# Position-table loads moved to the Activation DMA queue, and the expert-weight and input waits moved into the width branches of the PE program

A Trainium2 kernel in raw Bass, reviewed for correctness before it was run.

## The reference

~~~python
import numpy as np
import jax
import jax.numpy as jnp
def _softmax(x, axis=-1):
    return jax.nn.softmax(x, axis=axis)
def _gelu(x):
    return jax.nn.gelu(x, approximate=True)
def _silu(x):
    return jax.nn.silu(x)
def _sigmoid(x):
    return jax.nn.sigmoid(x)
def _layernorm(x, axis=-1, eps=1e-05):
    m = jnp.mean(x, axis=axis, keepdims=True)
    v = jnp.var(x, axis=axis, keepdims=True)
    return (x - m) / jnp.sqrt(v + eps)
def _scatter_add(tgt, idx, src, axis=0):
    return tgt.at[idx].add(src)
def _segment_sum(src, seg, n):
    return jax.ops.segment_sum(src, seg, n)
kernel_name = 'mk_vit_tower_d1_tok_img1024_r4_2e0b2f'
def setup_inputs(seed: int=0):
    np.random.seed(seed)
    _w = jnp.asarray
    def _rec_inputs():
        import jax
        import jax.numpy as jnp
        _rk = jax.random.key(seed)
        x = -0.00016672 + 0.999947 * jax.random.normal(jax.random.fold_in(_rk, 1), (16, 3, 96, 96), jnp.float32)
        return x
    x = _rec_inputs()
    def _L0_tok_setup():
        import jax, jax.numpy as jnp
        import numpy as np
        B, C, H, Wd = (64, 3, 96, 96)
        PH, PW, D = (16, 16, 256)
        PATCH_DIM = C * PH * PW
        N_TOK = H // PH * (Wd // PW)
        key = jax.random.key(seed)
        k1, k2, k3, k4, k5 = jax.random.split(key, 5)
        x = jax.random.normal(k1, (B, C, H, Wd), dtype=jnp.float32)
        W = jax.random.normal(k2, (D, PATCH_DIM), dtype=jnp.float32) * PATCH_DIM ** (-0.5)
        b = jax.random.normal(k3, (D,), dtype=jnp.float32) * 0.02
        cls_token = jax.random.normal(k4, (1, 1, D), dtype=jnp.float32)
        pos_embedding = jax.random.normal(k5, (1, N_TOK + 1, D), dtype=jnp.float32) * 0.02
        return {'x': x, 'W': W, 'b': b, 'cls_token': cls_token, 'pos_embedding': pos_embedding}
    _L0_tok_all = _L0_tok_setup()
    _L0_tok_in = {k: v for k, v in _L0_tok_all.items() if k in ('W', 'b', 'cls_token', 'pos_embedding')}
    del _L0_tok_all
    def _L0_attn_setup():
        import jax, jax.numpy as jnp
        import numpy as np
        B, S, DIN, DIM = (1, 1024, 256, 256)
        NH, NKV = (16, 4)
        HD = DIM // NH
        GS = NH // NKV
        key = jax.random.key(seed)
        ks = jax.random.split(key, 5)
        def w(k, shape, fan_in):
            return jax.random.normal(k, shape, jnp.float32) * fan_in ** (-0.5)
        return {'x': jax.random.normal(ks[0], (B, S, DIN), jnp.float32), 'wq': w(ks[1], (DIM, DIN), DIN), 'wk': w(ks[2], (NKV * HD, DIN), DIN), 'wv': w(ks[3], (NKV * HD, DIN), DIN), 'wo': w(ks[4], (DIM, DIM), DIM)}
    _L0_attn_all = _L0_attn_setup()
    _L0_attn_in = {k: v for k, v in _L0_attn_all.items() if k in ('wq', 'wk', 'wv', 'wo')}
    del _L0_attn_all
    def _L0_ffn_setup():
        import jax, jax.numpy as jnp
        import numpy as np
        NUM_EXPERTS = 8
        NUM_SELECTED = 2
        EXPERT_CAPACITY = 128
        NUM_GROUPS = 8
        def _routing(xg, w_router):
            G, T, H = xg.shape
            logits = jnp.einsum('gth,he->gte', xg, w_router)
            probs = jax.nn.softmax(logits, axis=-1)
            _gate, idx = jax.lax.top_k(probs, NUM_SELECTED)
            idx_kt = jnp.swapaxes(idx, 1, 2).reshape(G, -1)
            expert_mask = jax.nn.one_hot(idx_kt, NUM_EXPERTS, dtype=jnp.int32)
            priority = jnp.cumsum(expert_mask, axis=1) * expert_mask - 1
            priority = priority.reshape(G, NUM_SELECTED, T, NUM_EXPERTS)
            priority = jnp.swapaxes(priority, 1, 2).max(axis=2)
            dispatch = jax.nn.one_hot(priority, EXPERT_CAPACITY, dtype=xg.dtype)
            combine = probs[..., None] * dispatch
            return (dispatch, combine)
        key = jax.random.key(seed)
        k1, k2, k3, k4 = jax.random.split(key, 4)
        B, S, H, F = (8, 512, 256, 1024)
        return {'x': jax.random.normal(k1, (B, S, H), jnp.float32), 'w_router': jax.random.normal(k2, (H, NUM_EXPERTS), jnp.float32) * 0.02, 'wi': jax.random.normal(k3, (NUM_EXPERTS, H, F), jnp.float32) * 0.02, 'wo': jax.random.normal(k4, (NUM_EXPERTS, F, H), jnp.float32) * 0.02}
    _L0_ffn_all = _L0_ffn_setup()
    _L0_ffn_in = {k: v for k, v in _L0_ffn_all.items() if k in ('w_router', 'wi', 'wo')}
    del _L0_ffn_all
    return {'x': x, 'L0_tok_W': _L0_tok_in['W'], 'L0_tok_b': _L0_tok_in['b'], 'L0_tok_cls_token': _L0_tok_in['cls_token'], 'L0_tok_pos_embedding': _L0_tok_in['pos_embedding'], 'L0_attn_wq': _L0_attn_in['wq'], 'L0_attn_wk': _L0_attn_in['wk'], 'L0_attn_wv': _L0_attn_in['wv'], 'L0_attn_wo': _L0_attn_in['wo'], 'L0_ffn_w_router': _L0_ffn_in['w_router'], 'L0_ffn_wi': _L0_ffn_in['wi'], 'L0_ffn_wo': _L0_ffn_in['wo']}
def reference(x, L0_tok_W, L0_tok_b, L0_tok_cls_token, L0_tok_pos_embedding, L0_attn_wq, L0_attn_wk, L0_attn_wv, L0_attn_wo, L0_ffn_w_router, L0_ffn_wi, L0_ffn_wo):
    import jax
    import jax.numpy as jnp
    def _L0_tok_ref(x, W, b, cls_token, pos_embedding):
        import jax, jax.numpy as jnp
        import numpy as np
        B, C, H, Wd = (64, 3, 96, 96)
        PH, PW, D = (16, 16, 256)
        PATCH_DIM = C * PH * PW
        N_TOK = H // PH * (Wd // PW)
        Bc = x.shape[0]
        nh, nw = (H // PH, Wd // PW)
        patches = x.reshape(Bc, C, nh, PH, nw, PW)
        patches = patches.transpose(0, 2, 4, 1, 3, 5).reshape(Bc, nh * nw, PATCH_DIM)
        tokens = jnp.einsum('bnp,dp->bnd', patches, W) + b
        cls = jnp.broadcast_to(cls_token, (Bc, 1, D))
        tokens = jnp.concatenate([cls, tokens], axis=1)
        return tokens + pos_embedding
    def _L0_attn_ref(x, wq, wk, wv, wo):
        import jax, jax.numpy as jnp
        import numpy as np
        B, S, DIN, DIM = (1, 1024, 256, 256)
        NH, NKV = (16, 4)
        HD = DIM // NH
        GS = NH // NKV
        b, s, _ = x.shape
        q = (x @ wq.T).reshape(b, s, NKV, GS, HD)
        k = (x @ wk.T).reshape(b, s, NKV, HD)
        v = (x @ wv.T).reshape(b, s, NKV, HD)
        scale = jnp.asarray(HD ** 0.5, x.dtype)
        att = jnp.einsum('bsgmd,btgd->bgmst', q, k) / scale
        causal = jnp.triu(jnp.ones((s, s), bool), 1)
        att = jnp.where(causal, -jnp.inf, att)
        att = jax.nn.softmax(att, axis=-1)
        ctx = jnp.einsum('bgmst,btgd->bsgmd', att, v).reshape(b, s, DIM)
        return ctx @ wo.T
    def _L0_ffn_ref(x, w_router, wi, wo):
        import jax, jax.numpy as jnp
        import numpy as np
        NUM_EXPERTS = 8
        NUM_SELECTED = 2
        EXPERT_CAPACITY = 128
        NUM_GROUPS = 8
        def _routing(xg, w_router):
            G, T, H = xg.shape
            logits = jnp.einsum('gth,he->gte', xg, w_router)
            probs = jax.nn.softmax(logits, axis=-1)
            _gate, idx = jax.lax.top_k(probs, NUM_SELECTED)
            idx_kt = jnp.swapaxes(idx, 1, 2).reshape(G, -1)
            expert_mask = jax.nn.one_hot(idx_kt, NUM_EXPERTS, dtype=jnp.int32)
            priority = jnp.cumsum(expert_mask, axis=1) * expert_mask - 1
            priority = priority.reshape(G, NUM_SELECTED, T, NUM_EXPERTS)
            priority = jnp.swapaxes(priority, 1, 2).max(axis=2)
            dispatch = jax.nn.one_hot(priority, EXPERT_CAPACITY, dtype=xg.dtype)
            combine = probs[..., None] * dispatch
            return (dispatch, combine)
        B, S, H = x.shape
        T = B * S // NUM_GROUPS
        xg = x.reshape(NUM_GROUPS, T, H)
        dispatch, combine = _routing(xg, w_router)
        expert_in = jnp.einsum('gth,gtec->gech', xg, dispatch)
        h = jax.nn.gelu(jnp.einsum('gech,ehf->gecf', expert_in, wi))
        expert_out = jnp.einsum('gecf,efh->gech', h, wo)
        out = jnp.einsum('gech,gtec->gth', expert_out, combine)
        return out.reshape(B, S, H)
    h = _L0_tok_ref(x, L0_tok_W, L0_tok_b, L0_tok_cls_token, L0_tok_pos_embedding)
    h = h + _L0_attn_ref(_layernorm(h, axis=-1), L0_attn_wq, L0_attn_wk, L0_attn_wv, L0_attn_wo)
    h = h + _L0_ffn_ref(_layernorm(h, axis=-1), L0_ffn_w_router, L0_ffn_wi, L0_ffn_wo)
    return h
_drawn_inputs = setup_inputs
def setup_inputs(seed=0):
    import zlib
    import numpy as np
    out = dict(_drawn_inputs(seed))
    spreads = {}
    factors = {'L0_tok_pos_embedding': 2.708, 'L0_ffn_w_router': 2.749}
    for name, (base, spread) in spreads.items():
        noise = np.random.default_rng([zlib.crc32(name.encode()), seed]).standard_normal(out[name].shape)
        drawn = base * np.exp(spread * noise) if base else spread * noise
        out[name] = jnp.asarray(drawn.astype(out[name].dtype))
    for name, factor in factors.items():
        out[name] = (out[name] * factor).astype(out[name].dtype)
    return out
~~~

## The kernel before

This version passed the check below.

Parts that the change does not touch are left out, as marked.

~~~python
from contextlib import ExitStack
import numpy as np
import concourse.bass as bass
from concourse import mybir
F32 = mybir.dt.float32
BF16 = mybir.dt.bfloat16
I32 = mybir.dt.int32
U32 = mybir.dt.uint32
ALU = mybir.AluOpType
ACT = mybir.ActivationFunctionType
AX = mybir.AxisListType
P = 128
B, C, IMG, PATCH, D = 16, 3, 96, 16, 256
GRID = IMG // PATCH
S = GRID * GRID + 1
SP = S + 2
N = B * S
NC = -(-N // P)
LAST = N - (NC - 1) * P
KP = C * PATCH * PATCH // P
KD = D // P
NKV, GS, HD = 4, 4, 16
GT = NKV * S
MS = 2 * S
GV = NKV * (HD + 1)
IG = 2
NG = B // IG
BH = B // 2
HALF = N // 2
E, F, TOPK = 8, 1024, 2
FC = F // P
CAP = 224
CR = CAP // 2
WIDTHS = (128, 152, 192, CAP)
BLOCKS = -(-N // CAP)
EROWS = -(-BLOCKS * CAP // 64) * 64
EPS = 1e-5
NEG = -1e30
def most_tiles_over():
    best = np.zeros(N * TOPK + 1, int)
    for _ in range(E):
        nxt = best.copy()
        for extra in range(1, BLOCKS):
            need = CAP * extra + 1
            nxt[need:] = np.maximum(nxt[need:], best[:-need] + extra)
        best = nxt
    return int(best[-1])
OVER = most_tiles_over()
OVER += OVER % 2
T_END = E + OVER
ROWS = E * EROWS + (OVER + 1) * CAP
DW = D + 16
EXTRA = {
# ... lines 54 to 66 left out
CHUNK_BANK = [7, 7, 0, 1, 7]
C_IDENT = 0
C_AMASK = C_IDENT + P
C_GMASK = C_AMASK + GT
C_VMASK = C_GMASK + NKV
C_UPPER = C_VMASK + 2 * NKV
C_EXPERT = C_UPPER + P
C_BASE = C_EXPERT + E
C_LIMIT = C_BASE + E
C_TILE = C_LIMIT + BLOCKS - 1
C_WIDTH = C_TILE + OVER
C_END = C_WIDTH + len(WIDTHS) - 1
def constants():
# ... lines 80 to 89 left out
    c[:, C_BASE:C_BASE + E] = np.arange(E)[None] * EROWS
    c[:, C_LIMIT:C_LIMIT + BLOCKS - 1] = np.arange(1, BLOCKS)[None] * CAP
    c[:, C_TILE:C_TILE + OVER] = np.arange(OVER)[None]
    c[:, C_WIDTH:C_END] = WIDTHS[:-1]
# ... lines 94 to 108 left out
def vit_block(nc, patches, w_tok, embeddings, wq, wk, wv, wo, w_router, wi, w2, consts, pos_rows, out):
    ctx = ExitStack()
    with ctx:
        def sb(name, shape, dt=F32):
            return ctx.enter_context(nc.sbuf_tensor(name, shape, dt))
        def sem(name):
            return ctx.enter_context(nc.semaphore(name))
        rows = nc.dram_tensor("rows", [ROWS, DW], F32, kind="Internal").ap()
        patches_sb = sb("patches_sb", [P, KP, N])
        w_tok_sb = sb("w_tok_sb", [P, KP, D])
        pos_rows_sb = sb("pos_rows_sb", [3 * SP, N + 2])
        pos_rows_bf = sb("pos_rows_bf", [3 * SP, N], BF16)
        pos_sb = sb("pos_sb", [3 * SP, D])
        pos_bf = sb("pos_bf", [3 * SP, D], BF16)
        pos_part = sb("pos_part", [3 * SP, D], BF16)
# ... lines 124 to 182 left out
        width_of = sb("width_of", [1, E], I32)
        wi_sb = sb("wi_sb", [P, 2, KD, F])
        w2_sb = sb("w2_sb", [P, 2, FC, D])
        x_sb = sb("x_sb", [CR, 2, 2, DW])
        to = sb("to", [CR, 2, 2], I32)
        row_gate = sb("row_gate", [CR, 2])
        x_T = sb("x_T", [P, KD, CAP])
        hidT = sb("hidT", [P, FC, CAP])
        yT = sb("yT", [P, KD, CAP])
        y_sb = sb("y_sb", [CR, 2, D])
        ident = cst[:, C_IDENT:C_IDENT + P]
        ps = ctx.enter_context(nc.psum_tensor("ps", [P, 8, 512], F32))
        UP, DOWN, XT, YO = 0, 4, 6, 7
        pos_in = sem("pos_in")
        patch_in = [sem(f"patch_in{k}") for k in range(KP)]
        pos_ready = sem("pos_ready")
        const_in = sem("const_in")
        attn_in = sem("attn_in")
        wi_in = [sem(f"wi_in{i}") for i in range(2)]
        w2_in = [sem(f"w2_in{i}") for i in range(2)]
        cleared = sem("cleared")
        rows_ready = sem("rows_ready")
        const_ready = sem("const_ready")
        tok_done = sem("tok_done")
        h_ready = sem("h_ready")
        stats_ready = sem("stats_ready")
        root_ready = sem("root_ready")
        xn_ready = sem("xn_ready")
        xnT_done = sem("xnT_done")
        xnT_ready = sem("xnT_ready")
        twice_ready = sem("twice_ready")
        q_done = sem("q_done")
        q_ready = sem("q_ready")
        k_done = sem("k_done")
        k_ready = sem("k_ready")
        v_done = sem("v_done")
        v_ready = sem("v_ready")
        s_done = sem("s_done")
        top_ready = sem("top_ready")
        shifted = sem("shifted")
        p_ready = sem("p_ready")
        pT_done = sem("pT_done")
        pT_ready = sem("pT_ready")
        c_done = sem("c_done")
        rsum_ready = sem("rsum_ready")
        ctxn_ready = sem("ctxn_ready")
        cT_done = sem("cT_done")
        ctxT_ready = sem("ctxT_ready")
        wo_done = sem("wo_done")
        stats2_ready = sem("stats2_ready")
        root2_ready = sem("root2_ready")
        xn2_ready = sem("xn2_ready")
        h2_ready = sem("h2_ready")
        h2T_done = sem("h2T_done")
        h2T_ready = sem("h2T_ready")
        colsum_done = sem("colsum_done")
        logits_done = sem("logits_done")
        norm_ready = sem("norm_ready")
        neg_ready = sem("neg_ready")
        ex_ready = sem("ex_ready")
        both_ready = sem("both_ready")
        rank_done = sem("rank_done")
        place_ready = sem("place_ready")
        slots_ready = sem("slots_ready")
        over_ready = sem("over_ready")
        width_ready = sem("width_ready")
        over_cleared = sem("over_cleared")
        scattered = sem("scattered")
        x_in = [sem(f"x_in{i}") for i in range(2)]
        gates_ready = sem("gates_ready")
        to_ready = sem("to_ready")
        xT_done = sem("xT_done")
        xT_ready = sem("xT_ready")
        up_done = sem("up_done")
        hid_ready = sem("hid_ready")
        down_done = sem("down_done")
        yT_ready = sem("yT_ready")
        yo_done = sem("yo_done")
        y_ready = sem("y_ready")
        y_out = sem("y_out")
        gate_ready = sem("gate_ready")
        out_begun = sem("out_begun")
        step = sem("step")
        pool_step = sem("pool_step")
        block = ctx.enter_context(nc.Block())
        def over(eng):
            eng.wait_ge(over_ready, 1)
            return eng.value_load(over_any[0:1, 0:1], min_val=0, max_val=OVER) > 0
        @block.sync
        def _(sp):
            for k in range(KP):
                sp.dma_start(w_tok_sb[:, k, :], w_tok[:, k, :]).then_inc(patch_in[k], 16)
                sp.dma_start(patches_sb[:, k, :], patches[:, k, :]).then_inc(patch_in[k], 16)
                if k == KP // 2:
                    sp.dma_start(pos_sb[:, :], embeddings).then_inc(pos_in, 16)
                    sp.dma_start(pos_rows_sb[:, :], pos_rows).then_inc(pos_in, 16)
            sp.dma_start(cst[:, :], consts).then_inc(const_in, 16)
            for i in range(2):
                sp.dma_start(wk_sb[:, :, i, :], wk).then_inc(attn_in, 16)
            sp.dma_start(wq_sb[:, :, :, :], wq).then_inc(attn_in, 16)
            sp.dma_start(wv_sb[:, :, :], wv).then_inc(attn_in, 16)
            sp.dma_start(wo_sb[:, :, :], wo).then_inc(attn_in, 16)
            sp.dma_start(wr_sb[:, :, :], w_router.rearrange("(k p) e -> p k e", p=P)).then_inc(attn_in, 16)
            def clear(blocks, ready):
                sp.dma_start(blocks.rearrange("n (p r) d -> p n (r d)", r=2),
                             spare[:, :, :].rearrange("p r d -> p (r d)").unsqueeze(1)
                             .to_broadcast([CR, blocks.shape[0], 2 * DW])).then_inc(ready, 16)
            expert_rows = rows[0:E * EROWS, :].rearrange("(e m) d -> e m d", e=E)
            sp.wait_ge(cleared, 1)
            clear(expert_rows[:, 0:CAP, :], rows_ready)
            def load_wi(e, i):
                sp.dma_start(wi_sb[:, i, :, :],
                             wi[bass.ds(e, 1), :, :].rearrange("a (k p) f -> p (a k) f", p=P)
                             ).then_inc(wi_in[i], 16)
            def load_w2(e, i):
                sp.dma_start(w2_sb[:, i, :, :].rearrange("p k d -> p (k d)"),
                             w2[bass.ds(e, 1), :, :].rearrange("a (p k) d -> p (a k d)", p=P)
                             ).then_inc(w2_in[i], 16)
            def load_x(row, i):
                sp.dma_start(x_sb[:, i, :, :], rows[bass.ds(row, CAP), :].rearrange("(p r) d -> p r d", r=2)
                             ).then_inc(x_in[i], 16)
            def load_tile(t, i, row, e):
                sp.wait_ge(up_done, FC // 2 * (t - 1))
                load_wi(e, i)
                sp.wait_ge(xT_done, t - 1)
                sp.wait_ge(to_ready, t - 1)
                load_x(row, i)
                sp.wait_ge(down_done, t - 1)
                load_w2(e, i)
            for i in range(2):
                load_wi(i, i)
                load_w2(i, i)
            sp.dma_start(out[N:N + CAP, :].rearrange("(p r) d -> p r d", r=2), spare[:, :, 0:D]).then_inc(out_begun, 16)
            for c in range(NC):
                n = rows_of(c)
                sp.wait_ge(h2_ready, c + 1)
                sp.dma_start(out[c * P:c * P + n, :], h[0:n, c, :]).then_inc(out_begun, 16)
            sp.wait_ge(scattered, 16 * TOPK * NC)
            for i in range(2):
                load_x(i * EROWS, i)
            with sp.Fori(1, E // 2) as k:
                for i in range(2):
                    t = 2 * k + i
                    load_tile(t, i, t * EROWS, t)
            with sp.If(over(sp)):
                for j in range(1, BLOCKS):
                    clear(expert_rows[:, j * CAP:(j + 1) * CAP, :], over_cleared)
                clear(rows[E * EROWS:ROWS, :].rearrange("(n m) d -> n m d", m=CAP), over_cleared)
                sp.wait_ge(scattered, 2 * 16 * TOPK * NC)
                with sp.Fori(E // 2, T_END // 2) as k:
                    for i in range(2):
                        t = 2 * k + i
                        e = sp.value_load(over_tab[0:1, 0, bass.ds(t - E, 1)], min_val=0, max_val=E - 1)
                        row = sp.value_load(over_tab[0:1, 1, bass.ds(t - E, 1)], min_val=0, max_val=ROWS - CAP)
                        load_tile(t, i, row, e)
                sp.wait_ge(y_out, 32 * T_END)
            sp.wait_ge(y_out, 32 * E)
        @block.gpsimd
        def _(pool):
            steps = [0]
            def chain(ins):
                steps[0] += 1
                ins.then_inc(pool_step, 1)
                pool.wait_ge(pool_step, steps[0])
            chain(pool.memset(spare[:, :, :], 0.0))
            pool.iota(spare[:, :, D:D + 1].bitcast(I32), [[1, 2], [0, 1]], base=N,
                      channel_multiplier=2).then_inc(cleared, 1)
            chain(pool.memset(xr[:, :, :, D:DW], 0.0))
            pool.iota(xr[:, :, :, D:D + 1].bitcast(I32), [[P, NC], [0, TOPK], [0, 1]], base=0,
                      channel_multiplier=1).then_inc(rows_ready, 1)
            chain(pool.memset(half[:, :], -0.5))
            def root_of(c, wanted, ready):
                n = rows_of(c)
                pool.wait_ge(wanted, c + 1)
                pool.tensor_tensor(root[0:n, c:c + 1], var[0:n, c, 0:1], half[0:n, :], ALU.pow).then_inc(ready, 1)
# ... lines 358 to 377 left out
            scatter(3)
            scatter(4)
            def results(t, i):
                pool.wait_ge(y_ready, t + 1)
                if not (isinstance(t, int) and t == 0):
                    pool.wait_ge(y_out, 32 * t)
                pool.nop(nofuse=True)
                for r in range(2):
                    pool.indirect_dma_start(
                        out=out, out_offset=bass.IndirectOffsetOnAxis(ap=to[:, i, r:r + 1], axis=0),
                        in_=y_sb[:, r, :], in_offset=None, compute_op=ALU.add).then_inc(y_out, 16)
            pool.wait_ge(out_begun, 16 * (NC + 1))
            results(0, 0)
            with pool.Fori(1, E // 2) as k:
                results(2 * k - 1, 1)
                results(2 * k, 0)
            results(E - 1, 1)
            with pool.If(over(pool)):
                pool.wait_ge(over_cleared, 16 * BLOCKS)
                for c in range(NC):
                    scatter(c)
                with pool.Fori(E // 2, T_END // 2) as k:
                    results(2 * k, 0)
                    results(2 * k + 1, 1)
        @block.scalar
        def _(act):
            def first_rows(c):
                n = rows_of(c)
                act.wait_ge(tok_done, c + 1)
                act.activation(h[0:n, c, :], ps[0:n, c, 0:D], ACT.Copy).then_inc(h_ready, 1)
            def first_T(c):
                n = rows_of(c)
                act.wait_ge(xnT_done, c + 1)
                act.activation(xnT[:, :, c * P:c * P + n],
                               ps[:, 5 + c % 2, 0:KD * n].rearrange("p (k n) -> p k n", k=KD),
                               ACT.Copy).then_inc(xnT_ready, 1)
            def keys(j):
                act.wait_ge(k_done, j + 1)
                for g in range(NKV):
                    act.activation(kbd[:, BH * j:BH * j + BH, g, :],
                                   ps[:, 3 * j, 0:HALF].rearrange("p (b t) -> p b t", t=S), ACT.Copy,
                                   scale=cst[:, C_GMASK + g:C_GMASK + g + 1]).then_inc(k_ready, 1)
            def queries(j):
                for m in range(2):
                    act.wait_ge(q_done, 2 * j + m + 1)
                    act.activation(qT[:, BH * j:BH * j + BH, m, :],
                                   ps[:, (1, 4)[j] + m, 0:HALF].rearrange("p (b s) -> p b s", s=S),
                                   ACT.Copy).then_inc(q_ready, 1)
            def exps(i):
                act.wait_ge(shifted, i + 1)
                act.activation(prob[:, i % 2, :, :, :], prob[:, i % 2, :, :, :], ACT.Exp,
                               scale=HD ** -0.5).then_inc(p_ready, 1)
            def probs_out(i):
                for b in range(IG):
                    act.wait_ge(pT_done, 2 * i + b + 1)
                    act.activation(probT[:, b, :], ps[0:MS, 4 + b, 0:4 * MS], ACT.Copy).then_inc(pT_ready, 1)
            def context_out(i):
                act.wait_ge(cT_done, i + 1)
                act.activation(
                    ctxT[:, :, i * IG * S:(i + 1) * IG * S].rearrange("p m (b s) -> p b m s", s=S),
                    ps[:, 6, IG * 2 * GV:IG * 2 * GV + IG * MS].rearrange("p (b m s) -> p b m s", b=IG, m=2),
                    ACT.Copy).then_inc(ctxT_ready, 1)
            def extra(i, at):
                for stage, c in EXTRA.get((i, at), ()):
                    n = rows_of(c)
                    bank = CHUNK_BANK[c]
                    if stage == "X":
                        act.wait_ge(h2T_done, c + 1)
                        act.activation(xnT[:, :, c * P:c * P + n],
                                       ps[:, bank, D:D + KD * n].rearrange("p (k n) -> p k n", k=KD),
                                       ACT.Copy).then_inc(h2T_ready, 1)
                    if stage == "R":
                        act.wait_ge(neg_ready, c + 1)
                        act.activation(ex[0:n, c, :], best[0:n, c, :], ACT.Exp, bias=neg_top[0:n, c:c + 1],
                                       scale=rstd[0:n, c:c + 1], accum_out=den[0:n, c:c + 1]).then_inc(ex_ready, 1)
                        act.wait_ge(norm_ready, c + 1)
                        act.activation(xr[0:n, c, :, 0:D], h[0:n, c, :].unsqueeze(1).to_broadcast([n, TOPK, D]),
                                       ACT.Identity, bias=shift_n[0:n, c:c + 1],
                                       scale=rstd[0:n, c:c + 1]).then_inc(xn2_ready, 1)
            first_rows(0)
            first_rows(1)
            first_rows(2)
            first_rows(3)
            first_T(0)
            first_T(1)
            first_T(2)
            first_rows(4)
            act.wait_ge(const_in, 16)
            keys(0)
            queries(0)
            first_T(3)
            first_T(4)
            exps(0)
            keys(1)
            queries(1)
            probs_out(0)
            exps(1)
            for i in range(NG):
                extra(i, "a")
                if i + 1 < NG:
                    probs_out(i + 1)
                context_out(i)
                if i + 2 < NG:
                    exps(i + 2)
                extra(i, "b")
            def hidden(t):
                for q in range(FC // 2):
                    act.wait_ge(up_done, FC // 2 * t + q + 1)
                    act.activation(hidT[:, 2 * q:2 * q + 2, :],
                                   ps[:, UP + q, 0:2 * CAP].rearrange("p (k n) -> p k n", k=2),
                                   ACT.Gelu_apprx_tanh).then_inc(hid_ready, 1)
            with act.Fori(0, E) as t:
                hidden(t)
            with act.If(over(act)):
                with act.Fori(E, T_END) as t:
                    hidden(t)
        @block.vector
        def _(dve):
            steps = [0]
            def chain(ins):
                dve.wait_ge(step, counted(ins))
            def counted(ins):
                steps[0] += 1
                ins.then_inc(step, 1)
                return steps[0]
            dve.memset(ps[:, UP:UP + FC // 2, HALF:2 * CAP], 0.0).then_inc(const_ready, 1)
            dve.memset(ones_bf[:, :], 1.0).then_inc(const_ready, 1)
            dve.memset(mean_of[:, :], 1.0 / D).then_inc(const_ready, 1)
            dve.wait_ge(pos_in, 32)
            chain(dve.tensor_copy(pos_part[:, :], pos_sb[:, :]))
            chain(dve.scalar_tensor_tensor(pos_sb[:, :], pos_part[:, :], pos_rows_sb[:, N:N + 1], pos_sb[:, :],
                                           ALU.mult, ALU.add))
            chain(dve.tensor_copy(pos_part[:, :], pos_sb[:, :]))
            dve.scalar_tensor_tensor(pos_bf[:, :], pos_part[:, :], pos_rows_sb[:, N + 1:N + 2], pos_sb[:, :],
                                     ALU.mult, ALU.add).then_inc(pos_ready, 1)
            dve.tensor_copy(pos_rows_bf[:, :], pos_rows_sb[:, 0:N]).then_inc(pos_ready, 1)
            var_at = {}
            def moments(c, ready):
                n = rows_of(c)
                chain(dve.bn_stats(stats[0:n, c, :], h[0:n, c, :]))
                chain(dve.bn_aggr(mv[0:n, c, :], stats[0:n, c, :]))
                dve.tensor_scalar(var[0:n, c, 0:1], mv[0:n, c, 1:2], EPS, None, ALU.add).then_inc(ready, 1)
                var_at[c] = counted(dve.tensor_scalar(var[0:n, c, 1:2], mv[0:n, c, 1:2], EPS, -0.5,
                                                      ALU.add, ALU.mult))
            def normalise(c, wanted, dst, src, ready):
                n = rows_of(c)
                r, w = root[0:n, c:c + 1], newton[0:n, c:c + 1]
                dve.wait_ge(wanted, c + 1)
                dve.wait_ge(step, steps[0])
                chain(dve.tensor_scalar(w, r, var[0:n, c, 1:2], r, ALU.mult, ALU.mult))
                chain(dve.tensor_scalar(rstd[0:n, c:c + 1], w, 1.5, r, ALU.add, ALU.mult))
                dve.tensor_scalar(dst, src, mv[0:n, c, 0:1], rstd[0:n, c:c + 1],
                                  ALU.subtract, ALU.mult).then_inc(ready, 1)
            def doubled(j):
                for i in range(2):
                    dve.tensor_copy(
                        twice[:, :, BH * j:BH * j + BH, i, :],
                        xnT[:, :, j * HALF:(j + 1) * HALF].rearrange("p k (b s) -> p k b s", s=S)
                    ).then_inc(twice_ready, 1)
# ... lines 537 to 672 left out
            chain(dve.tensor_tensor(o_block[:, :], j_of, o_block[:, :], ALU.subtract))
            chain(dve.tensor_scalar(o_block[:, :], o_block[:, :], 1.0, float(CAP), ALU.add, ALU.mult))
            chain(dve.scalar_tensor_tensor(o_row[:, :], o_expert[:, :], float(EROWS), o_block[:, :],
                                           ALU.mult, ALU.add))
# ... lines 677 to 679 left out
            def rows_T(t):
                dve.wait_ge(xT_done, t + 1)
                dve.tensor_copy(x_T[:, :, :],
                                ps[:, XT, 0:KD * CAP].rearrange("p (k n) -> p k n", k=KD)).then_inc(xT_ready, 1)
            def targets(t, i):
                if not (isinstance(t, int) and t < 2):
# ... lines 686 to 690 left out
            def result(t):
                dve.wait_ge(down_done, t + 1)
                dve.tensor_copy(yT[:, :, :], ps[:, DOWN:DOWN + KD, 0:CAP]).then_inc(yT_ready, 1)
                dve.wait_ge(yo_done, t + 1)
                if not (isinstance(t, int) and t == 0):
# ... lines 696 to 723 left out
        def _(pe):
            def embed(c, k):
                n = rows_of(c)
                pe.matmul(ps[0:n, c, 0:D], patches_sb[:, k, c * P:c * P + n], w_tok_sb[:, k, :],
                          start=(k == 0), stop=False)
                if k == KP - 1:
                    pe.matmul(ps[0:n, c, 0:D], pos_rows_bf[:, c * P:c * P + n], pos_bf[:, :],
                              start=False, stop=True).then_inc(tok_done, 1)
# ... lines 732 to 740 left out
            pe.wait_ge(const_ready, 1)
            for k in range(KP):
                pe.wait_ge(patch_in[k], 32)
                if k == KP - 1:
                    pe.wait_ge(pos_ready, 2)
                for c in range(2):
                    embed(c, k)
            for k in range(KP):
                embed(2, k)
            pe.wait_ge(const_in, 16)
            for k in range(KP):
                embed(3, k)
            first_T(0)
            first_T(1)
            for k in range(KP):
                embed(4, k)
                if k == KP // 2:
                    first_T(2)
            def project(j):
# ... lines 760 to 779 left out
            def scores(i, m):
                for b in range(IG):
                    dst = ps[0:MS, 2 * (i % 2) + m, b * GT:(b + 1) * GT]
                    pe.matmul(dst, ident_bf[0:MS, 0:MS], amask[0:MS, :], start=True, stop=False)
                    mm = pe.matmul(
                        dst, qT[m * 64:m * 64 + 64, IG * i + b, :, :].rearrange("p m s -> p (m s)"),
                        kbd[m * 64:m * 64 + 64, IG * i + b, :, :].rearrange("p g t -> p (g t)"),
                        start=False, stop=True)
# ... lines 788 to 843 left out
                                           start=(k == 0), stop=(k == KD - 1))
                        mm.then_inc(logits_done, 1)
                    if stage == "K":
                        pe.wait_ge(both_ready, c + 1)
                        pe.matmul(ps[0:n, bank, 16:16 + E], ones_bf[0:1, 0:n], base_bf[:, :], start=True, stop=False)
                        for d in range(c):
                            pe.matmul(ps[0:n, bank, 16:16 + E], ones_bf[0:P, 0:n], both[:, d, :],
                                      start=False, stop=False)
                        mm = pe.matmul(ps[0:n, bank, 16:16 + E], upper_bf[0:n, 0:n], both[0:n, c, :],
                                       start=False, stop=True)
                        if c == NC - 1:
                            for d in range(NC):
                                r = rows_of(d)
                                mm = pe.matmul(ps[0:n, bank, 32:32 + E], ones_bf[0:r, 0:n], both[0:r, d, :],
                                               start=(d == 0), stop=(d == NC - 1))
                        mm.then_inc(rank_done, 1)
            project(0)
            first_T(3)
            values(0)
            first_T(4)
            pe.wait_ge(const_ready, 7)
            pe.wait_ge(q_ready, 2)
            pe.wait_ge(k_ready, NKV)
            scores(0, 0)
            scores(0, 1)
            pe.wait_ge(xnT_ready, NC)
            pe.wait_ge(h_ready, NC)
            project(1)
            values(1)
            pe.wait_ge(v_ready, 3)
            for k in range(KD):
                mm = pe.matmul(ps[:, 7, 0:E], mean_of[:, :], wr_sb[:, k, :], start=(k == 0), stop=(k == KD - 1))
            mm.then_inc(colsum_done, 1)
            pe.wait_ge(k_ready, 2 * NKV)
            pe.wait_ge(q_ready, 4)
            scores(1, 0)
            scores(1, 1)
            pe.wait_ge(v_ready, 5)
            probs_T(0)
            for i in range(NG):
                more = i + 2 < NG
                if more:
                    pe.wait_ge(shifted, i + 1)
                    scores(i + 2, 0)
                context(i)
                if i == NG - 2:
                    pe.wait_ge(shifted, NG)
                extra(i, "a")
                if more:
                    scores(i + 2, 1)
                if i + 1 < NG:
                    probs_T(i + 1)
                context_T(i)
                extra(i, "b")
            def rows_T(t, i, k):
                pe.wait_ge(x_in[i], 16 * (k + 1))
                if not (isinstance(t, int) and t == 0):
                    pe.wait_ge(xT_ready, t)
                for m in range(KD):
                    for r in range(2):
                        at = m * CAP + r * CR
                        mm = pe.transpose(ps[:, XT, at:at + CR], x_sb[:, i, r, m * P:(m + 1) * P],
                                          ident[0:CR, 0:CR])
                mm.then_inc(xT_done, 1)
            def width(e):
                return pe.value_load(width_of[0:1, bass.ds(e, 1)], min_val=0, max_val=len(WIDTHS) - 1)
            def by_width(w, product):
                if w is None:
                    product(CR)
                    return
                def up_to(j):
                    if j == 0:
                        product(WIDTHS[0] // 2)
                        return
                    with pe.If(w > j - 1):
                        product(WIDTHS[j] // 2)
                    with pe.Else():
                        up_to(j - 1)
                up_to(len(WIDTHS) - 1)
            def up(t, i, w):
                def product(n):
                    for q in range(FC // 2):
                        if not (isinstance(t, int) and t == 0):
                            pe.wait_ge(hid_ready, FC // 2 * (t - 1) + q + 1)
                        for f in (2 * q, 2 * q + 1):
                            dst = ps[:, UP + q, (f % 2) * CAP:(f % 2 + 1) * CAP].rearrange("p (r n) -> p r n", r=2)
                            for k in range(KD):
                                mm = pe.matmul(dst[:, :, 0:n], wi_sb[:, i, k, f::FC],
                                               x_T[:, k, :].rearrange("p (r n) -> p r n", r=2)[:, :, 0:n],
                                               start=(k == 0), stop=(k == KD - 1))
                        mm.then_inc(up_done, 1)
                by_width(w, product)
            def down(t, i, w):
                def product(n):
                    for f in range(FC):
                        if f % 2 == 0:
                            pe.wait_ge(hid_ready, FC // 2 * t + f // 2 + 1)
                        for k in range(KD):
                            dst = ps[:, DOWN + k, 0:CAP].rearrange("p (r n) -> p r n", r=2)
                            mm = pe.matmul(dst[:, :, 0:n], w2_sb[:, i, f, k * P:(k + 1) * P],
                                           hidT[:, f, :].rearrange("p (r n) -> p r n", r=2)[:, :, 0:n],
                                           start=(f == 0), stop=(f == FC - 1))
                    mm.then_inc(down_done, 1)
                by_width(w, product)
            def result_T(t):
                pe.wait_ge(yT_ready, t + 1)
                if not (isinstance(t, int) and t == 0):
                    pe.wait_ge(y_ready, t)
                for r in range(2):
                    for k in range(KD):
                        at = r * D + k * P
                        mm = pe.transpose(ps[0:CR, YO, at:at + P], yT[:, k, r * CR:(r + 1) * CR], ident)
                mm.then_inc(yo_done, 1)
            def start(t, i, k, w):
                rows_T(t, i, k)
                pe.wait_ge(wi_in[i], 16 * (k + 1))
                pe.wait_ge(xT_ready, t + 1)
                up(t, i, w)
            def tile(t, i, k, k_next, sized):
                rows_T(t + 1, 1 - i, k_next)
                w = width(t) if sized else None
                pe.wait_ge(w2_in[i], 16 * (k + 1))
                down(t, i, w)
                w = width(t + 1) if sized else None
                pe.wait_ge(wi_in[1 - i], 16 * (k_next + 1))
                pe.wait_ge(xT_ready, t + 2)
                up(t + 1, 1 - i, w)
                result_T(t)
            def finish(t, i, k, w):
                pe.wait_ge(w2_in[i], 16 * (k + 1))
                down(t, i, w)
                result_T(t)
            def tiles(first, end, sized):
                tile(first, 0, first // 2, first // 2, sized)
                with pe.Fori(first // 2 + 1, end // 2) as k:
                    tile(2 * k - 1, 1, k - 1, k, sized)
                    tile(2 * k, 0, k, k, sized)
            pe.wait_ge(width_ready, 1)
            start(0, 0, 0, width(0))
            tiles(0, E, True)
            finish(E - 1, 1, E // 2 - 1, width(E - 1))
            with pe.If(over(pe)):
                start(E, 0, E // 2, None)
                tiles(E, T_END, False)
                finish(T_END - 1, 1, T_END // 2 - 1, None)
def kernel(x, L0_tok_W, L0_tok_b, L0_tok_cls_token, L0_tok_pos_embedding, L0_attn_wq, L0_attn_wk, L0_attn_wv,
           L0_attn_wo, L0_ffn_w_router, L0_ffn_wi, L0_ffn_wo):
    import concourse.bacc as bacc
    from concourse.bass_utils import run_bass_kernel_spmd
    x, w, wq, wk, wv, wo = (np.asarray(a) for a in (x, L0_tok_W, L0_attn_wq, L0_attn_wk, L0_attn_wv, L0_attn_wo))
    patches = np.zeros((C * PATCH * PATCH, N), x.dtype)
    patches.reshape(-1, B, S)[:, :, 1:] = \
        x.reshape(B, C, GRID, PATCH, GRID, PATCH).transpose(1, 3, 5, 0, 2, 4).reshape(-1, B, S - 1)
    def by_partition(a):
        return np.ascontiguousarray(a.reshape(a.shape[0] // P, P, -1).transpose(1, 0, 2))
    q = wq.T.reshape(D, NKV, 2, 2, HD).transpose(0, 3, 2, 1, 4).reshape(KD, P, 2, P).transpose(1, 0, 2, 3)
    o = wo.T.reshape(NKV, 2, 2, HD, D).transpose(2, 1, 0, 3, 4).reshape(2, P, D).transpose(1, 0, 2)
    embeddings = np.concatenate([np.asarray(L0_tok_pos_embedding)[0], np.asarray(L0_tok_b)[None],
                                 np.asarray(L0_tok_cls_token)[0]])
    arrays = {
        "patches": by_partition(patches), "w_tok": by_partition(w.T), "embeddings": np.tile(embeddings, (3, 1)),
        "wq": np.ascontiguousarray(q), "wk": by_partition(wk.T), "wv": by_partition(wv.T),
        "wo": np.ascontiguousarray(o), "w_router": np.asarray(L0_ffn_w_router),
        "wi": np.asarray(L0_ffn_wi), "w2": np.asarray(L0_ffn_wo),
        "consts": constants(), "pos_rows": position_rows(),
    }
    nc = bacc.Bacc("TRN2", target_bir_lowering=False, num_devices=1)
    args = [nc.dram_tensor(f"in_{n}", a.shape, mybir.dt.from_np(a.dtype), kind="ExternalInput").ap()
            for n, a in arrays.items()]
    out = nc.dram_tensor("out", (N + CAP, D), F32, kind="ExternalOutput").ap()
    vit_block(nc, *args, out)
    r = run_bass_kernel_spmd(nc, [{f"in_{n}": a for n, a in arrays.items()}], core_ids=[0])
    return r.results[0]["out"][:N].reshape(B, S, D)
~~~

## The change

The two position-table loads leave the patch stream on the SP queue and are issued first on the Activation queue, so the patch chunks are not held up and the tables arrive early. On the PE, the waits for `wi_in`, `xT_ready` and `w2_in` move into the `product` bodies of `up` and `down`. The PE can then load the width and take its branch before it stalls on data. The inner contraction index is renamed so that the trip index `k` can be passed through.

~~~diff
--- before.py
+++ after.py
@@ -272,11 +272,8 @@
         def _(sp):
             for k in range(KP):
                 sp.dma_start(w_tok_sb[:, k, :], w_tok[:, k, :]).then_inc(patch_in[k], 16)
                 sp.dma_start(patches_sb[:, k, :], patches[:, k, :]).then_inc(patch_in[k], 16)
-                if k == KP // 2:
-                    sp.dma_start(pos_sb[:, :], embeddings).then_inc(pos_in, 16)
-                    sp.dma_start(pos_rows_sb[:, :], pos_rows).then_inc(pos_in, 16)
             sp.dma_start(cst[:, :], consts).then_inc(const_in, 16)
             for i in range(2):
                 sp.dma_start(wk_sb[:, :, i, :], wk).then_inc(attn_in, 16)
             sp.dma_start(wq_sb[:, :, :, :], wq).then_inc(attn_in, 16)
@@ -453,8 +450,10 @@
                         act.wait_ge(norm_ready, c + 1)
                         act.activation(xr[0:n, c, :, 0:D], h[0:n, c, :].unsqueeze(1).to_broadcast([n, TOPK, D]),
                                        ACT.Identity, bias=shift_n[0:n, c:c + 1],
                                        scale=rstd[0:n, c:c + 1]).then_inc(xn2_ready, 1)
+            act.dma_start(pos_sb[:, :], embeddings).then_inc(pos_in, 16)
+            act.dma_start(pos_rows_sb[:, :], pos_rows).then_inc(pos_in, 16)
             first_rows(0)
             first_rows(1)
             first_rows(2)
             first_rows(3)
@@ -919,29 +918,32 @@
                         product(WIDTHS[j] // 2)
                     with pe.Else():
                         up_to(j - 1)
                 up_to(len(WIDTHS) - 1)
-            def up(t, i, w):
+            def up(t, i, k, w):
                 def product(n):
+                    pe.wait_ge(wi_in[i], 16 * (k + 1))
+                    pe.wait_ge(xT_ready, t + 1)
                     for q in range(FC // 2):
                         if not (isinstance(t, int) and t == 0):
                             pe.wait_ge(hid_ready, FC // 2 * (t - 1) + q + 1)
                         for f in (2 * q, 2 * q + 1):
                             dst = ps[:, UP + q, (f % 2) * CAP:(f % 2 + 1) * CAP].rearrange("p (r n) -> p r n", r=2)
-                            for k in range(KD):
-                                mm = pe.matmul(dst[:, :, 0:n], wi_sb[:, i, k, f::FC],
-                                               x_T[:, k, :].rearrange("p (r n) -> p r n", r=2)[:, :, 0:n],
-                                               start=(k == 0), stop=(k == KD - 1))
+                            for m in range(KD):
+                                mm = pe.matmul(dst[:, :, 0:n], wi_sb[:, i, m, f::FC],
+                                               x_T[:, m, :].rearrange("p (r n) -> p r n", r=2)[:, :, 0:n],
+                                               start=(m == 0), stop=(m == KD - 1))
                         mm.then_inc(up_done, 1)
                 by_width(w, product)
-            def down(t, i, w):
+            def down(t, i, k, w):
                 def product(n):
+                    pe.wait_ge(w2_in[i], 16 * (k + 1))
                     for f in range(FC):
                         if f % 2 == 0:
                             pe.wait_ge(hid_ready, FC // 2 * t + f // 2 + 1)
-                        for k in range(KD):
-                            dst = ps[:, DOWN + k, 0:CAP].rearrange("p (r n) -> p r n", r=2)
-                            mm = pe.matmul(dst[:, :, 0:n], w2_sb[:, i, f, k * P:(k + 1) * P],
+                        for m in range(KD):
+                            dst = ps[:, DOWN + m, 0:CAP].rearrange("p (r n) -> p r n", r=2)
+                            mm = pe.matmul(dst[:, :, 0:n], w2_sb[:, i, f, m * P:(m + 1) * P],
                                            hidT[:, f, :].rearrange("p (r n) -> p r n", r=2)[:, :, 0:n],
                                            start=(f == 0), stop=(f == FC - 1))
                     mm.then_inc(down_done, 1)
                 by_width(w, product)
@@ -955,24 +957,18 @@
                         mm = pe.transpose(ps[0:CR, YO, at:at + P], yT[:, k, r * CR:(r + 1) * CR], ident)
                 mm.then_inc(yo_done, 1)
             def start(t, i, k, w):
                 rows_T(t, i, k)
-                pe.wait_ge(wi_in[i], 16 * (k + 1))
-                pe.wait_ge(xT_ready, t + 1)
-                up(t, i, w)
+                up(t, i, k, w)
             def tile(t, i, k, k_next, sized):
                 rows_T(t + 1, 1 - i, k_next)
                 w = width(t) if sized else None
-                pe.wait_ge(w2_in[i], 16 * (k + 1))
-                down(t, i, w)
+                down(t, i, k, w)
                 w = width(t + 1) if sized else None
-                pe.wait_ge(wi_in[1 - i], 16 * (k_next + 1))
-                pe.wait_ge(xT_ready, t + 2)
-                up(t + 1, 1 - i, w)
+                up(t + 1, 1 - i, k_next, w)
                 result_T(t)
             def finish(t, i, k, w):
-                pe.wait_ge(w2_in[i], 16 * (k + 1))
-                down(t, i, w)
+                down(t, i, k, w)
                 result_T(t)
             def tiles(first, end, sized):
                 tile(first, 0, first // 2, first // 2, sized)
                 with pe.Fori(first // 2 + 1, end // 2) as k:
~~~

## The check

The check is the build for the chip, then a run in the instruction-level simulator with its race detector on. The run must end, and the outputs must be finite and agree with the reference within bounds. The ways it can end:

A. it passes
B. a data race: two accesses to the same memory (SBUF, PSUM or DRAM) that nothing orders, a PSUM bank conflict among them
C. a semaphore race: a wait that different increments can meet, or an increment or clear that is not ordered with a wait and can change what the wait sees
D. deadlock or hang: instructions wait on each other for ever, whether the build finds the cycle, the simulator stops, or the run times out
E. NaN or inf turns up in an output or on the way
F. wrong values: finite, but they differ from the reference by more than the check allows
G. a read of memory that was never written or still holds another tile's data, or an access out of bounds
H. the build refuses the kernel: no space, an operand or instruction that the hardware rules do not allow, or a check of the builder such as low-precision accumulation
I. the chip stops the program with an error

## The review, before the run

**Most doubtful: the waits moved under `pe.If` / `pe.Else`.** Every path through `up_to` ends in exactly one `product(...)`, and `w is None` calls `product(CR)`. The waits therefore run once per `up` or `down` on any path. Old order on the PE: width load, waits, branch, matmuls. New order: width load, branch, waits, matmuls. Only the branch sits between the two places, and it touches neither `wi_sb`, `w2_sb` nor `x_T`.

**Wait values, call by call.**
- `start(0, 0, 0, …)`: `wi_in[0]` >= 16 and `xT_ready` >= 1, as before.
- `tile(t, i, k, k_next)`: `down(t, i, k, w)` waits `w2_in[i]` >= 16(k+1). `up(t + 1, 1 - i, k_next, w)` waits `wi_in[1-i]` >= 16(k_next+1) and `xT_ready` >= (t+1)+1 = t+2. All equal the removed lines.
- Loop trip k, first half, `tile(2k-1, 1, k-1, k)`: `w2_in[1]` >= 16k, `wi_in[0]` >= 16(k+1), `xT_ready` >= 2k+1.
- Loop trip k, second half, `tile(2k, 0, k, k)`: `w2_in[0]` and `wi_in[1]` >= 16(k+1), `xT_ready` >= 2k+2.
- `finish(E - 1, 1, E // 2 - 1, …)`: `w2_in[1]` >= 64, which is four loads of slot 1 over eight experts.
- Overflow: `start(E, 0, E // 2, None)` waits `wi_in[0]` >= 80 and `xT_ready` >= 9, as before.

**Index shadowing.** An inner `for k in range(KD)` left in `product` would make `k` local and break the new waits. Both loops now use `m` throughout: `wi_sb[:, i, m, f::FC]`, `x_T[:, m, :]`, `start=(m == 0)`, `ps[:, DOWN + m, …]`, `m * P`. The `down` flags still use `f`. All callers (`start`, `tile`, `finish`) pass four arguments.

**Run-time wait values inside branches.** `16 * (k + 1)` and `t + 1` are register expressions in the loop. The version that passed already waited inside the same branches on `FC // 2 * (t - 1) + q + 1`, with equal expressions in If and Else. The new element is that `xT_ready` >= 2k+1 is first formed in a branch, and `rows_T` of the next tile then forms the same value outside it. That is harmless unless the builder reuses a register across the join, which the existing sibling branches argue against.

**Several waits before one matmul.** There are now up to three (`wi_in`, `xT_ready`, `hid_ready`). The attention part already stacks `const_ready`, `q_ready` and `k_ready` before `scores`.

**Buffer reuse.**
- `load_tile` still waits for `up_done`, `xT_done`, `to_ready` and `down_done`; none of their increments moved.
- `x_T` is written by DVE after `xT_done` and read after `xT_ready`.
- PSUM banks `UP` are still guarded by `hid_ready`. Banks `DOWN`, `XT` and `YO` keep their existing order.

**Position loads.**
- `pos_sb` and `pos_rows_sb` each have one DMA writer, now on ACT. Each adds 16 to `pos_in`, and DVE waits `pos_in` >= 32, so only two complete transfers satisfy it.
- Nothing on SP depended on these loads, and `patch_in[k]` still collects 2 × 16 against a wait of 32.
- The Trainium skill's DMA page lists SP and ACT as the issuers of hardware-generated DMAs, and these are plain float32 copies with no cast.
- Shapes are unchanged: 3·39 = 117 partitions, rows of 256 and 594 elements.
- ACT issues both before `first_rows(0)` and waits on nothing first, so no cycle arises with `pos_ready` or `tok_done`.
- Earlier arrival cannot reorder DVE, whose first `memset` of `ps` still precedes `pe.wait_ge(const_ready, 1)`.

**Numerics and initialisation.** The matmuls, their operands and the accumulation order are the same. No new bytes are read.

The place that deserves the least trust is the register-valued waits in the nested branches.

Chances: A 93%, B 1.5%, C 1%, D 1.5%, E 0.3%, F 0.7%, G 0.5%, H 1.2%, I 0.3%.

Forecast: A

## The result

The version passed the check.

## Which parts matter

Each of these was run through the same check:

- the change without its part at lines 276 to 278 (from `if k == KP // 2:`) of the kernel before: failed with a data race ("RaceCondition: Single-core race (core 0) / WRITE(pos_sb) without proper synchronization with prior op WRITE(pos_sb) that updates pos_in to 16, but this WRITE only waited on pos_in >= 0. Both are SDMA packets (numbered per (queue, engine) ring, over the whole run, in the order their producers registered them): prior is packets on HWDGE queue of Activation (qActDynamicHW) engines 0,1,2,3,4,5,6,7,8,9,10,11,12 (#0 on engine 0); current is packets on HWDGE queue of SP (qSPDynamicHW) engines 0,1,2,3,4,5,6,7,8,9,10,11,12 (#8 on engine 0): different DMA queues, ")

## Why

**Position tables.** The run with a part left out decides this place. The change adds two loads on the Activation queue and deletes the same two from the SP loop. With the SP pair kept, the check failed with a data race: two writes of `pos_sb`, one from the Activation queue and one from the SP queue. The current write had "only waited on pos_in >= 0". Nothing orders two DMAs on different queues unless one issuer waits, directly or through other engines, for the other's completion, and neither did.

In the passing version each table has one DMA writer. Both new loads add 16 to `pos_in`, and DVE stands at `dve.wait_ge(pos_in, 32)` before the first `tensor_copy` of `pos_sb`. Two transfers of 16 make 32, so the wait is met only when both have finished.

Although the two DMAs share one semaphore, the wait is for their whole sum, so a partial count of one cannot stand in for the other. With all four loads in place the sum would be 64. A wait for 32 could then be met by parts of several transfers. The race detector reported the double write first, so what that wait would have done was not run.

The patch loads do not depend on where the tables are issued. `patch_in[k]` still receives 2 × 16 against `pe.wait_ge(patch_in[k], 32)`. ACT issues its DMAs before `first_rows(0)`, hence before its first wait on `tok_done`. That matters because the PE needs `pos_ready` to reach `tok_done`, DVE needs `pos_in` to reach `pos_ready`, and `pos_in` now comes from ACT. Had the loads been placed after `first_rows(0)`, ACT would wait for `tok_done`, which waits through that chain for loads ACT had not issued. That order was not run.

**Weight and input waits.** `up` and `down` run `product` once on each path: every If/Else leaf of `up_to` calls it, and `w is None` calls it directly. The waits at its head still precede every read of `wi_sb`, `x_T` or `w2_sb`.

The arguments give the old values. In loop trip k, `tile(2 * k - 1, 1, k - 1, k, sized)` leads to these waits:
- `w2_in[1]` >= 16k, through `down(t, i, k, w)`.
- `wi_in[0]` >= 16(k+1) and `xT_ready` >= 2k+1, through `up(t + 1, 1 - i, k_next, w)`.

The second call of the trip waits for `w2_in[0]` and `wi_in[1]` >= 16(k+1), and for `xT_ready` >= 2k+2.

**Slips that were close by (not run).**
- Passing `k` in place of `k_next` to `up` would lower the first wait on `wi_in[0]` to 16k. For k = 1 that is 16, already met by expert 0's load, so this wait would no longer ask for expert 2's load into the same slot. The other calls of `tile` have `k == k_next` and would hide it.
- Keeping `for k in range(KD)` inside `product` would make `k` local there, so `16 * (k + 1)` above it would fail while the kernel is being built. The rename to `m` prevents this.

**Buffer reuse.** In `load_tile`, SP still waits for `up_done`, `xT_done`, `to_ready` and `down_done` before it refills a slot. Those increments stay on the last instruction of each reading group on the PE, and in code that is left out for `to_ready`.

**Not settled.** Nothing shown says which width branches the input took, or whether the overflow path under `over(pe)` ran. Whether the new places save any time is not shown either. No run was made with the branch part left out.

## On a chip

Nothing shown was run on a chip. The Trainium skill's DMA page says that loads issued from several engines share the same 16 DMA engines and interleave, so any gain from the Activation queue has to be measured. By the same page's rule 117 partitions spread over 13 engines, the count in the race report, and the sequencer supplies the other three increments at once; the wait for the full 32 is sound in spite of this.

## The review in hindsight

The review was right. Two steps decided it: listing the wait values call by call, with `tile(2k-1, 1, k-1, k)` worked out separately from `tile(2k, 0, k, k)`, and counting the writers of the position tables: "each have one DMA writer, now on ACT".

The second step is the one the left-out run confirms: with the SP pair still present, `pos_sb` has two unordered writers and the check fails. The review put its doubt on "the register-valued waits in the nested branches". The version passed there too, but no run isolates that part, so its argument from the waits already inside those branches is consistent with the pass and not separately proved.

It could have said that the deletion on SP is necessary and not merely tidy. On the place of the ACT loads it gave the right reason, that both are issued before `first_rows(0)`, "so no cycle arises"; it did not spell out the chain from `pos_in` through `pos_ready` to `tok_done` that makes a place after `first_rows(0)` dangerous.

## What to carry to other kernels

When a DMA moves to another engine's queue, check that the old issue is gone: the same load on two queues with no wait between them is two unordered writes, and a shared semaphore does not order them. Sum the increments again against the consumer's wait, which must ask for the full total of all transfers that may have been issued on that semaphore by then with no wait between them. When waits move into a helper or a branch, write out every wait value per call and per loop half before and after, most carefully in the calls whose two slot counters differ.
